# A change to a kernel

A Trainium2 kernel in raw Bass. Each change is traced through the code before it is run; then its result is given, and at the end why.

## The inputs

The reference program's inputs, by name, type and shape:

~~~text
L0_attn_a_x: float32 [2, 1024, 128]
L0_attn_a_Wq: float32 [128, 128]
L0_attn_a_Wk: float32 [128, 128]
L0_attn_a_Wv: float32 [128, 128]
L0_attn_a_Wo: float32 [128, 128]
L0_attn_b_fwd_a_logit: float32 [128]
L0_attn_b_fwd_Wx: float32 [128, 128]
L0_attn_b_fwd_bx: float32 [128]
L0_attn_b_fwd_Wgx: float32 [128, 128]
L0_attn_b_fwd_bgx: float32 [128]
L0_attn_b_fwd_Wga: float32 [128, 128]
L0_attn_b_fwd_bga: float32 [128]
L0_attn_b_fwd_Wo: float32 [128, 128]
L0_attn_b_fwd_bo: float32 [128]
L0_attn_b_bwd_a_logit: float32 [128]
L0_attn_b_bwd_Wx: float32 [128, 128]
L0_attn_b_bwd_bx: float32 [128]
L0_attn_b_bwd_Wgx: float32 [128, 128]
L0_attn_b_bwd_bgx: float32 [128]
L0_attn_b_bwd_Wga: float32 [128, 128]
L0_attn_b_bwd_bga: float32 [128]
L0_attn_b_bwd_Wo: float32 [128, 128]
L0_attn_b_bwd_bo: float32 [128]
L0_attn_b_ld_W: float32 [128, 128]
L0_attn_b_ld_b: float32 [128]
L0_ffn_weight: float32 [128, 128]
L0_ffn_alpha: float32 [1]
L0_ffn_bias: float32 [128]
L1_attn_a_Wq: float32 [128, 128]
L1_attn_a_Wk: float32 [128, 128]
L1_attn_a_Wv: float32 [128, 128]
L1_attn_a_Wo: float32 [128, 128]
L1_attn_a_bo: float32 [128]
L1_attn_b_W_query: float32 [16, 128, 8]
L1_attn_b_W_key: float32 [16, 128, 8]
L1_attn_b_W_val: float32 [16, 128, 8]
L1_attn_b_W_out: float32 [16, 8, 128]
L1_ffn_Wg: float32 [128, 8]
L1_ffn_We: float32 [128, 128]
L1_ffn_be: float32 [128]
~~~

## The kernel

This version passes the check below. Parts that the changes do not touch are left out, as marked.

~~~python
from contextlib import ExitStack
import numpy as np
import concourse.bass as bass
from concourse import mybir
ALU = mybir.AluOpType
ACT = mybir.ActivationFunctionType
AX = mybir.AxisListType
F32 = mybir.dt.float32
BF16 = mybir.dt.bfloat16
F16 = mybir.dt.float16
P = 128
B, S = 2, 1024
N = B * S
NC = N // 512
NT = N // P
H, D = 16, 8
# ... lines 17 to 19 left out
HALF = 16
QT = P - 1 - 2 * HALF
WT = -(-S // QT)
QW = WT * QT
KW = WT * P
PADW = HALF + QW + HALF + 3
E = 8
CAP = N // E
NEG = -1.0e30
UNITS = B * H
# ... lines 30 to 36 stand in the diff
RUN_LAYER = (1, 1, 2, 2, 2)
RUN_CHUNKS = ((0, 1), (2, 3), (0, 1), (2,), (3,))
# ... lines 39 to 43 left out
WG = ((0, 4), (4, 4), (8, 3))
# ... lines 45 to 50 left out
BI = {n: i for i, n in enumerate(B_NAMES)}
def build(nc, xT, weights, biases, wg, out, stages=8):
    with ExitStack() as ctx:
        def sb(name, shape, dt=F32):
# ... lines 55 to 66 stand in the diff
        wide = ctx.enter_context(nc.psum_tensor("wide", [P, 6, 512], F32))
        def bk(i):
            return wide[:, i, :] if i < 6 else bank[i - 6][:, :]
        x = sb("x", [P, N])
        xcsq = sb("xcsq", [P, 2 * N])
        xc, sq = xcsq[:, 0:N], xcsq[:, N:2 * N]
        xp = sb("xp", [P, B, PADW])
# ... lines 74 to 76 left out
        ident = sb("ident", [P, P])
# ... lines 78 to 86 left out
        hmask = sb("hmask", [P, H])
# ... lines 88 to 97 left out
        eas = sb("eas", [P, 4])
# ... lines 99 to 116 stand in the diff
        res = sb("res", [P, 3, 512])
        ln_std_s, ln_rstd_s = xc[:, 0:512], xc[:, 512:1024]
        KQs = sb("KQs", [P, PAIRS * B * QW], BF16)
        qopw = KQs[:, :].rearrange("p (n c) -> p n c", n=PAIRS)
        qop = KQs[:, 0:PAIRS * N].rearrange("p (n c) -> p n c", n=PAIRS)
        nmf = sb("nmf", [P, 4, 4])
# ... lines 123 to 136 stand in the diff
        o0s = sb("o0s", [H, B, D + 1])
        z0 = sb("z0", [H, B, H, D])
        q0x = sb("q0x", [H, B, 3])
        q0o = sb("q0o", [P, B])
# ... lines 141 to 147 stand in the diff
        moh = sb("moh", [P, NT * E])
# ... lines 149 to 156 left out
        q0_const = sem("q0_const")
# ... lines 158 to 167 left out
        win_first, win_ready = sem("win_first"), sem("win_ready")
# ... lines 169 to 175 stand in the diff
        ws_ready, ws_exp = sem("ws_ready"), sem("ws_exp")
        wv_done = sem("wv_done")
# ... lines 178 to 185 stand in the diff
        nm_out = [sem(f"nm_out{i}") for i in range(4)]
# ... lines 187 to 204 left out
        c_first, c_second, c_third = sem("c_first"), sem("c_second"), sem("c_third")
# ... lines 206 to 220 left out
        QCH = ((0, 5), (5, 5), (10, 1))
        def chunks():
            for b in range(B):
# ... lines 224 to 230 stand in the diff
        QK_W = B * (len(QCH) + len(WG))
        FULL_CHUNKS = [(i, 2 * b + y) for b in range(B) for i in "kqv" for y in range(2)]
        CBUF = 3
        def halves(layer):
            m = 8 * (layer - 1)
# ... lines 236 to 243 stand in the diff
        def place(i):
            blk, h = i % SLOTS // H, i % H
# ... lines 246 to 258 left out
        START = (4 * 35, 4 * 67, 4 * 99, 4 * 115, 4 * ALL_SLOTS)
# ... lines 260 to 266 stand in the diff
                    if name == "we1" and len(RUN_CHUNKS[r]) == 1:
                        continue
                    if tick - START[r] == TICK[name] and (r < 2 or TICK[name] <= TICK["add"]):
# ... lines 270 to 294 left out
        def _(sp):
            for c in range(NC):
                sp.dma_start(xch(x, c), xT[:, 512 * c:512 * c + 512]).then_inc(x_loaded, 16)
                sp.wait_ge(x_loaded, 16 * (c + 1))
# ... lines 299 to 329 stand in the diff
                    rows = mw_dram[u, 0:2 * WT, 0:QT].rearrange("(a y) q -> a y q", a=2)
                    sp.dma_start(qopw[r + KR:r + KR + 2, p, QW * b:QW * b + QW].rearrange("a (y q) -> a y q", q=QT),
                                 rows).then_inc(nm_in[u % 8], 16)
# ... lines 333 to 337 left out
                def batch_in(b):
                    for j in range(4):
# ... lines 340 to 392 stand in the diff
                    sp.wait_ge(nm_out[j % 4], 16 * (j // 4 + 1))
                    at, o = S * b + 512 * y, 8 * (i % 2)
                    sp.dma_start(qop[r + KR:r + KR + 2, p, at:at + 512],
# ... lines 396 to 404 left out
                def block_in(blk):
                    for j in range(4):
                        sp.wait_ge(o_out[j], 16 * (UNITS + H * (blk + 1)) // 4)
# ... lines 408 to 456 stand in the diff
                heads_out(ALL_SLOTS - 1)
# ... lines 458 to 463 left out
        def _(pool):
            n = [0]
            def step(ins):
                n[0] += 1
                ins.then_inc(c_steps, 1)
                pool.wait_ge(c_steps, n[0])
# ... lines 470 to 483 left out
            pool.memset(onesb[:, :], 1.0).then_inc(ones_rows, 1)
            step(pool.memset(V[:, :, :, D:D + 1], 1.0))
            step(pool.memset(hmask[:, :], 1.0))
            select(hmask[:, :], ALU.is_ge, 0.0, 0, [[-D, H]], 1)
# ... lines 488 to 494 stand in the diff
            select(identb[:, :], ALU.not_equal, 1.0, 0, [[-1, P]], 1)
            step(pool.memset(maskq[:, :, :], 0.0))
            select(maskq[:, :, 0:P - 1], ALU.is_ge, NEG, 0, [[0, WT], [1, P - 1]], -1)
# ... lines 498 to 515 left out
            select(sel[:, :, :], ALU.is_ge, 0.0, 0, [[P, 4], [1, P]], -D)
            select(sel[:, :, :], ALU.is_ge, 0.0, D - 1, [[-P, 4], [-1, P]], D)
            step(pool.memset(selw[:, :, :], 0.0))
# ... lines 519 to 524 stand in the diff
                if j >= 4:
# ... lines 526 to 528 left out
                pool.tensor_tensor(second, nm, first, ALU.subtract).then_inc(nm_split, 1)
# ... lines 530 to 532 left out
            if nst > 0:
                for u in range(UNITS):
                    pool.wait_ge(wx_read, len(WG) * (u + 1))
                    split_shift(u, nmw[0:QT, u % 4, :], QT, u, 0)
            def recurrent():
# ... lines 538 to 540 left out
                for n in range(2 * NC):
                    pool.wait_ge(r_decay, n + 1)
                    a = rb[:, 1, 512 * n:512 * n + 512]
                    pool.tensor_tensor(rc[:, 512 * n:512 * n + 512], a, a, ALU.mult).then_inc(r_square, 1)
                for i, (d, c) in enumerate(ORDER):
                    if c >= 2:
# ... lines 547 to 550 left out
                        pool.tensor_tensor(g, g, rc[:, 512 * n:512 * n + 512], ALU.mult).then_inc(r_drive, 1)
            for t in range(1, 5):
# ... lines 553 to 558 stand in the diff
                    for c in RUN_CHUNKS[r]:
                        pool.tensor_tensor(xch(sq, c), xch(xc, c), xch(xc, c), ALU.mult).then_inc(c_square, 1)
# ... lines 561 to 564 left out
                if name[0:4] == "part":
# ... lines 566 to 575 stand in the diff
                if n >= AHEAD - 1:
# ... lines 577 to 583 left out
        def _(pe):
            def mm(o, l, r, start=True, stop=True, **kw):
                return nc.tensor.matmul(o, l, r, start=start, stop=stop, **kw)
# ... lines 587 to 645 left out
            def project_window():
# ... lines 647 to 649 left out
                for n, (kind, b, mov, cols, at) in enumerate(chunks()):
                    if n >= CBUF:
# ... lines 652 to 654 left out
                        else:
                            pe.wait_ge(residue, count)
                    if kind == "k" and at == 0:
                        pe.wait_ge(win_first, b + 1)
                        pe.wait_ge(win_ready, b + 1)
# ... lines 660 to 666 stand in the diff
                        m += 1
                        free.append((kind, m))
                    ins.then_inc(proj_mm, 1)
            def project_full(layer):
                done = []
                for n, (kind, c, m) in enumerate(halves(layer)):
                    if n >= CBUF:
                        was, count = done[n - CBUF]
                        if was == "v":
                            pe.wait_ge(fp_v, count)
# ... lines 677 to 679 left out
                    o, wn = bk(4 + n % CBUF), w("w%s%d" % (kind, layer))
# ... lines 681 to 688 left out
            def zero_scores(b):
                if b:
# ... lines 691 to 706 stand in the diff
                for b in range(B):
                    for t in range(WT):
                        ins = mm(bk(7)[0:H, 160 * b:160 * b + H * (D + 1)], s0t[:, b, t, :],
# ... lines 710 to 718 left out
            def keep_busy(count, o):
                cols = maskk[:, :, :].rearrange("p t k -> p (t k)")[:, 0:512]
                for _ in range(count):
                    mm(o, identb[:, :], cols)
            def windowed_attention():
# ... lines 724 to 736 stand in the diff
                       maskq[0:QT, t:t + k, :].rearrange("p t k -> p (t k)"))
# ... lines 738 to 745 left out
                def mask_scores(u, g):
                    n = len(WG) * u + g
# ... lines 748 to 753 stand in the diff
# ... lines 754 to 819 left out
            def spread_means():
                pe.wait_ge(xn_ready, NC * 5)
                pe.wait_ge(mt_add, 4)
                for c in range(NC):
                    for g in range(4):
                        ins = mm(bk(g)[:, P * c:P * c + P], rowsel[32 * g:32 * g + 32, :],
# ... lines 826 to 833 stand in the diff
# ... lines 834 to 839 left out
                def maximum(i, c, half):
                    n = m_index[i, c]
# ... lines 842 to 848 stand in the diff
                    k0 = S * b + 512 * half
                    ins = mm(wide[:, 2 * (n % 2) + half, :], qop[r:r + KR, p, q0:q0 + P], kop[r:r + KR, p, k0:k0 + 512])
                    if half:
                        ins.then_inc(mx_ready, 1)
                def scores(i, t):
# ... lines 854 to 857 left out
                    mm(score_entry(s_index[i, t]), kop[r:r + KR + 2, p, k0:k0 + P],
                       qop[r:r + KR + 2, p, q0:q0 + 512]).then_inc(sc_ready, 1)
# ... lines 860 to 873 left out
                def chain(r, name):
                    chunks, layer = RUN_CHUNKS[r], RUN_LAYER[r]
# ... lines 876 to 933 left out
                    if name in ("v0", "v1"):
# ... lines 935 to 938 left out
# ... lines 939 to 950 stand in the diff
# ... lines 951 to 1049 left out
        def _(act):
            def fn(o, i, f, **kw):
                return nc.scalar.activation(o, i, f, **kw)
# ... lines 1053 to 1082 left out
                root(3)
# ... lines 1084 to 1090 stand in the diff
                    fn(o, r, ACT.Copy).then_inc(part2, 1)
                before = None
                m = 0
                for n, (kind, b, _, cols, at) in enumerate(chunks()):
                    src = bk(n % CBUF)[:, 0:cols]
                    act.wait_ge(proj_mm, n + 1)
                    if kind == "v":
# ... lines 1098 to 1123 stand in the diff
                    act.wait_ge(fp_mm, n + 1)
                    src = bk(4 + n % CBUF)
                    if kind == "v":
                        fn(V[:, 4 * c:4 * c + 4, :, 0:D], src.rearrange("p (t h d) -> p t h d", h=H, d=D),
# ... lines 1128 to 1154 stand in the diff
                    act.wait_ge(ws_ready, n + 1)
# ... lines 1156 to 1159 left out
                def values_out(u):
# ... lines 1161 to 1163 left out
                    fn(ow[:, u % 4, :], bk(6 + u % 2)[:, 0:OW], ACT.Copy).then_inc(pv_evac, 1)
# ... lines 1165 to 1170 left out
            def full_attentions():
# ... lines 1172 to 1183 left out
                def chain(r, name):
# ... lines 1185 to 1194 left out
                    if name == "exp":
                        act.wait_ge(mx_read, m_index[r, "logits"] + 1)
                        v = me[:, ts, :]
                        fn(v, v, ACT.Exp).then_inc(c_exp, 1)
                    if name in ("we0", "we1"):
# ... lines 1200 to 1203 left out
                        fn(mgb[:, 512 * j:512 * j + 512], bk(4 + e % 3), ACT.Identity, bias=bcol("be")).then_inc(sc_exp, 1)
# ... lines 1205 to 1213 stand in the diff
                        fn(V[:, t0:t0 + 4, :, 0:D], bk(4 + e % 3).rearrange("p (t h d) -> p t h d", h=H, d=D),
                           ACT.Copy).then_inc(sc_exp, 1)
# ... lines 1216 to 1271 left out
        def _(dve):
            def tt(o, a, b, op):
                return nc.vector.tensor_tensor(o, a, b, op)
# ... lines 1275 to 1314 left out
            def ternary():
                dve.wait_ge(tw_sum, 1)
                nc.vector.tensor_scalar(ts_[:, 1:2], bk(6)[:, 400:401], 1.0 / (P * P), 0.7,
                                        ALU.mult, ALU.mult).then_inc(tw, 1)
                dve.wait_ge(tw, 2)
                nc.vector.tensor_scalar(ts_[:, 2:3], ts_[:, 1:2], -1.0, None, ALU.mult).then_inc(tw, 1)
                dve.wait_ge(tw, 3)
                nc.vector.tensor_scalar(tg[:, 0, :], w("tern"), ts_[:, 1:2], bcol("alpha"), ALU.is_gt, ALU.mult)
                nc.vector.tensor_scalar(tg[:, 1, :], w("tern"), ts_[:, 2:3], bcol("alpha"), ALU.is_lt,
                                        ALU.mult).then_inc(tw, 1)
                dve.wait_ge(tw, 4)
                tt(tern[:, :], tg[:, 0, :], tg[:, 1, :], ALU.subtract).then_inc(tw, 1)
# ... lines 1327 to 1363 stand in the diff
                        k = int(kind == "q")
# ... lines 1365 to 1380 stand in the diff
                for t in range(0, WT, 5):
                    c = min(5 * QT, S - t * QT)
# ... lines 1383 to 1388 left out
                nc.vector.tensor_scalar(s0s[:, b, 1:2], s0s[:, b, 0:1], -SCALE, None, ALU.mult).then_inc(g0v, 1)
# ... lines 1390 to 1457 left out
            def true_x():
                dve.wait_ge(mt_spread, 1)
                dve.wait_ge(b_sum, 1)
                for c in range(NC):
                    v = quarters(xch(x, c))
                    nc.vector.scalar_tensor_tensor(v, wide[:, 0:4, P * c:P * c + P], bmean[:, 0:1], v, ALU.add,
                                                   ALU.add).then_inc(x_out, 1)
            def full_attentions():
# ... lines 1466 to 1483 left out
                def chain(r, name):
# ... lines 1485 to 1532 left out
                    if name == "count":
                        before = wide[:, k, 0:tiles * E].rearrange("p (t e) -> p t e", e=E)
# ... lines 1535 to 1546 left out
                    if name == "gate":
                        dve.wait_ge(sc_exp, s_index[r, "we%d" % (len(chunks) - 1)] + 1)
                        v = mgb[:, 0:P * tiles]
                        tt(xc[:, span], both, v, ALU.mult).then_inc(mx_read, 1)
                    if name == "add" and r == LAST:
                        dve.wait_ge(mx_read, m_index[r, "gate"] + 1)
                        tt(x[:, span], x[:, span], xc[:, span], ALU.add).then_inc(c_x, 1)
                    if name in ("k0", "k1", "q0", "q1"):
                        q, j = int(name[0] == "q"), int(name[1])
                        m = 4 * r + 2 * q + j
# ... lines 1557 to 1563 stand in the diff
                        maximum(i, c)
# ... lines 1565 to 1597 left out
            def recurrent():
# ... lines 1599 to 1619 left out
                for i, (d, c) in enumerate(ORDER[0:NC]):
                    at = 512 * (NC * d + c)
# ... lines 1622 to 1640 left out
            for stage in range(5):
# ... lines 1642 to 1649 left out
                    ffn(stage // 2)
# ... lines 1651 to 1658 stand in the diff
    from concourse.bass_utils import run_bass_kernel_spmd
    a = {k: np.asarray(v) for k, v in inputs.items()}
    def rows(name):
# ... lines 1662 to 1685 left out
~~~

## The check

Each version is built for the chip and then run in the instruction-level simulator with its race detector on. The run must end, and the outputs must be finite and agree with the reference within bounds. A version can fail by a data race, a semaphore race, a deadlock, NaN or inf, wrong values, a read of memory that it has not written, or a refusal by the build. The simulator fills memory that was never written with NaN and refuses most reads of bytes that still belong to an earlier tile.

## Change 1, to the kernel above

~~~diff
--- before.py
+++ after.py
@@ -30,7 +30,9 @@
 KT = S // P
 PAIRS = H // 2
 KR = 48
-ROW_PARTS = ((2, 1, 0, 1, 0, 0), (0, 1, 2, 0, 1, 0))
+BLOCK = ((1, 2, 3), (2, 1, 0))
+AGAIN = (0, 3)
+PRODUCTS = ((3, 2), (2, 2), (2, 1), (1, 2), (1, 1), (1, 0))
 GROUPS = 4
 SLOTS = 4 * H
 ALL_SLOTS = 2 * SLOTS
@@ -55,12 +57,8 @@
             return ctx.enter_context(nc.sbuf_tensor(name, shape, dt))
         def sem(name):
             return ctx.enter_context(nc.semaphore(name))
-        qw_dram = nc.dram_tensor("qw_dram", (KR, H, B * QW), BF16).ap()
-        kw_dram = nc.dram_tensor("kw_dram", (KR + 2, H, B * KW), BF16).ap()
         mw_dram = nc.dram_tensor("mw_dram", (UNITS, 32, P), BF16).ap()
         ow_dram = nc.dram_tensor("ow_dram", (B, H, 32, 4 * OW), F32).ap()
-        qf_dram = nc.dram_tensor("qf_dram", (KR, H, N), BF16).ap()
-        kf_dram = nc.dram_tensor("kf_dram", (KR + 2, H, N), BF16).ap()
         m_dram = nc.dram_tensor("m_dram", (ALL_SLOTS // 2, 32, P), BF16).ap()
         o_dram = nc.dram_tensor("o_dram", (8, H, 32, 4, P), F32).ap()
         bank = [ctx.enter_context(nc.psum_tensor(f"bank{i}", [P, 512], F32)) for i in range(2)]
@@ -99,18 +97,19 @@
         big = sb("big", [P, 7 * N])
         V = sb("V", [P, B * WT, H, D + 1])
         aT = sq
-        xwin = xcsq[:, 0:B * KW].rearrange("p (b t k) -> p b t k", b=B, t=WT)
-        scr = sb("scr", [P, B * KW + 3 * (KW + QW) // 2 + 1])
-        kf = scr[:, 0:B * KW]
-        partw = scr[:, B * KW:].bitcast(BF16)
-        partk = partw[:, 0:3 * KW].rearrange("p (n c) -> p n c", n=3)
-        partq = partw[:, 3 * KW:3 * (KW + QW)].rearrange("p (n c) -> p n c", n=3)
+        xwin = [xcsq[:, o:o + KW].rearrange("p (t k) -> p t k", t=WT) for o in (0, 2 * N - KW)]
+        scr = sb("scr", [P, 6496])
         ptw = scr[:, 0:4 * QW].rearrange("p (n c) -> p n c", n=4)
         ow = scr[:, 4 * QW:4 * QW + 4 * OW].rearrange("p (n c) -> p n c", n=4)
-        kopw = big[:, 0:PAIRS * B * KW // 2].bitcast(BF16).rearrange("p (n c) -> p n c", n=PAIRS)
+        o = PAIRS * B * KW // 2
+        kopw = big[:, 0:o].bitcast(BF16).rearrange("p (n c) -> p n c", n=PAIRS)
+        def blocks(t, at, cols):
+            return t[:, at:at + 2 * cols].bitcast(BF16).rearrange("p (n c) -> p n c", n=4)
+        partk = [blocks(scr, 0, KW), blocks(big, o, KW)]
+        partq = [blocks(scr, 2 * KW, QW), blocks(xcsq, 0, QW)]
         kop = big[:, 0:4 * N].bitcast(BF16).rearrange("p (n c) -> p n c", n=PAIRS)
         ptf = big[:, 4 * N:6 * N].rearrange("p (n c) -> p n c", n=PTS)
-        partf = scr[:, 0:3072].bitcast(BF16).rearrange("p (n i c) -> p n i c", n=2, i=3)
+        partf = [[blocks(t, 2 * S * i, S) for i in range(2)] for t in (scr, xcsq)]
         of = big[:, 6 * N:6 * N + 512].rearrange("p (n c) -> p n c", n=4)
         denf = big[0:4 * H, 6 * N + 512:6 * N + 1024].rearrange("p (n c) -> p n c", n=4)
         rdenf = big[0:4 * H, 6 * N + 1024:6 * N + 1536].rearrange("p (n c) -> p n c", n=4)
@@ -123,14 +122,13 @@
         nms = sb("nms", [P, 4, 32], BF16)
         nmt = sb("nmt", [P, 4, 32], BF16)
         nmw = sb("nmw", [P, 4, WT])
-        onesb = sb("onesb", [P, 2 * H * B * KW // P], BF16)
+        onesb = sb("onesb", [P // 2, PAIRS * B * KW // 64], BF16)
         sel = sb("sel", [4 * H, 4, P])
         selw = sb("selw", [P, 8, P])
         denw = sb("denw", [P, B, P])
-        q0f = sb("q0f", [P, B])
-        q0m = sb("q0m", [P, B, H])
-        o = PAIRS * B * KW // 2
-        s0 = big[0:H, o:o + B * WT * P].rearrange("p (b t k) -> p b t k", b=B, t=WT)
+        q0f = sb("q0f", [P, B, 3])
+        q0m = sb("q0m", [P, B, 3, H], BF16)
+        s0 = [t[0:H, o - KW:o].rearrange("p (t k) -> p t k", t=WT) for t, o in ((scr, 6496), (xcsq, 2 * N))]
         s0s = sb("s0s", [H, B, 4])
         s0t = sb("s0t", [P, B, WT, H])
         o0 = sb("o0", [H, B, H, D + 1])
@@ -141,7 +139,7 @@
         rg = big[:, 0:3 * N].rearrange("p (n t) -> p n t", n=3)
         rb = big[:, 3 * N:7 * N].rearrange("p (n t) -> p n t", n=2)
         rc = xcsq
-        mgb = scr[:, 3072:3072 + S]
+        mgb = scr[:, 4 * S:5 * S]
         lns = sb("lns", [P, 2, NT])
         me = sb("me", [P, NT, E])
         mw = sb("mw", [P, NT, E])
@@ -169,7 +167,7 @@
         proj_mm = sem("proj_mm")
         part1, residue = sem("part1"), sem("residue")
         part2, part3, part_v = sem("part2"), sem("part3"), sem("part_v")
-        partw_out = [sem(f"partw_out{i}") for i in range(2)]
+        q0_parts = sem("q0_parts")
         q0_max = sem("q0_max")
         op_in = [sem(f"op_in{i}") for i in range(4 * GROUPS)]
         wx_ready, wx_read = sem("wx_ready"), sem("wx_read")
@@ -178,8 +176,8 @@
         w_den, w_in, w_rden = sem("w_den"), sem("w_in"), sem("w_rden")
         fp_mm, fp_first, fp_res = sem("fp_mm"), sem("fp_first"), sem("fp_res")
         fp_second, fp_third, fp_v = sem("fp_second"), sem("fp_third"), sem("fp_v")
-        part_out = [sem(f"part_out{i}") for i in range(2)]
-        ones_rows, ones_out = sem("ones_rows"), sem("ones_out")
+        fp_again, c_again = sem("fp_again"), sem("c_again")
+        ones_rows, ones_in = sem("ones_rows"), sem("ones_in")
         sc_ready, sc_exp = sem("sc_ready"), sem("sc_exp")
         mx_ready, mx_read = sem("mx_ready"), sem("mx_read")
         nm_first, nm_split, nm_turned = sem("nm_first"), sem("nm_split"), sem("nm_turned")
@@ -224,7 +222,7 @@
                 for t, n in QCH:
                     yield "q", b, xp[:, b, HALF + t * QT:HALF + (t + n) * QT], n * QT, t * QT
                 for t, n in WG:
-                    yield "k", b, xwin[:, b, t:t + n, :], n * P, t * P
+                    yield "k", b, xwin[b][:, t:t + n, :], n * P, t * P
                 for t, n in WG:
                     yield "v", b, None, n * P, b * WT + t
         CHUNKS_W = B * (len(QCH) + 2 * len(WG))
@@ -236,8 +234,7 @@
             for i, c in FULL_CHUNKS:
                 yield i, c, m
                 m += i != "v"
-        LOADS_W = {2: 4, 6: 5, 10: 6, 14: 7}
-        LOADS = {1: 2, 5: 3, 9: 4, 13: 5, 17: 6, 21: 7}
+        HEADS = [4 * g + odd + 2 * j for g in range(H // 4) for odd in range(2) for j in range(2)]
         def place_w(u):
             b, h = u // H, u % H
             return b, h // 2, 64 * (h % 2), h
@@ -260,7 +257,7 @@
         LAST = RUNS - 1
         END = START[LAST] + TICK["add"] + 1
         FILL = {"sel": 26, "wo": 3, "mean1": 3, "var1": 6, "norm1": 4, "logits": 3, "gate": 8}
-        STORE, LOAD = 17, (21, 23, 25, 27)
+        LOAD = 19
         def steps_at(tick):
             for r in range(RUNS):
                 for name in TICK:
@@ -299,31 +296,25 @@
             sp.dma_start(W[:, :, :], weights).then_inc(w_loaded, 16)
             sp.dma_start(bias[:, :], biases).then_inc(w_loaded, 16)
             sp.dma_start(wgs[:, :], wg).then_inc(w_loaded, 16)
+            def ones_rows_in(t):
+                cols = t.shape[1] * t.shape[2] // 64
+                for r in (KR, KR + 1, 64 + KR, 64 + KR + 1):
+                    row = t[r:r + 1, :, :].rearrange("r n c -> r (n c)").rearrange("r (a c) -> r a c", c=cols)
+                    sp.dma_start(row, onesb[:, 0:cols]).then_inc(ones_in, 16)
+            def rows_in(dst, r, k, h, src, signal):
+                for a in range(2):
+                    o = a if k else 1 - a
+                    sp.dma_start(dst[r + KR // 2 * a:r + KR // 2 * (a + 1)], src[D * h:D * h + D, o:o + 3, :]).then_inc(signal, 16)
             sp.wait_ge(ones_rows, 1)
-            for dram in (kw_dram, kf_dram):
-                cols = dram.shape[2] * H * 2 // P
-                sp.dma_start(dram[KR:KR + 2, :, :].rearrange("r h c -> (r h c)").rearrange("(p c) -> p c", c=cols),
-                             onesb[:, 0:cols]).then_inc(ones_out, 16)
+            ones_rows_in(kopw)
             def turned(s, dst):
                 sp.wait_ge(nm_turned, s + 1)
                 sp.dma_start(dst.rearrange("j (g q) -> g j q", g=4), nmt[:, s % 4, :]).then_inc(nm_out[s % 4], 16)
             def windowed_attention():
-                def store(b, k):
-                    sp.wait_ge(part3, 2 * len(WG) * b + len(WG) * (2 - k))
-                    for j, i in enumerate(ROW_PARTS[k]):
-                        if k:
-                            dst, src = qw_dram[j * D:j * D + D, :, QW * b:QW * b + QW], partq[:, i, :]
-                        else:
-                            dst, src = kw_dram[j * D:j * D + D, :, KW * b:KW * b + KW], partk[:, i, :]
-                        sp.dma_start(dst.rearrange("d h c -> h d c"), src).then_inc(partw_out[k], 16)
-                def load_group(g):
-                    b, p0 = g // 4, g % 4 * 2
-                    for odd in range(2):
-                        r, h = 64 * odd, slice(2 * p0 + odd, 2 * p0 + 4, 2)
-                        sp.dma_start(kopw[r:r + KR + 2, p0:p0 + 2, KW * b:KW * b + KW],
-                                     kw_dram[:, h, KW * b:KW * b + KW]).then_inc(op_in[2 * g + odd], 16)
-                        sp.dma_start(qopw[r:r + KR, p0:p0 + 2, QW * b:QW * b + QW],
-                                     qw_dram[:, h, QW * b:QW * b + QW]).then_inc(op_in[2 * g + odd], 16)
+                def load_head(b, h):
+                    p, r, s = h // 2, 64 * (h % 2), op_in[2 * (4 * b + h // 4) + h % 2]
+                    rows_in(kopw[:, p, KW * b:KW * b + KW], r, 0, h, partk[b], s)
+                    rows_in(qopw[:, p, QW * b:QW * b + QW], r, 1, h, partq[b], s)
                 def shift(u):
                     b, p, r, h = place_w(u)
                     sp.wait_ge(nm_out[u % 4], 16 * (u // 4 + 1))
@@ -340,53 +331,38 @@
                         sp.wait_ge(o_out[j], 16 * H * (b + 1) // 4)
                     sp.dma_start(denw[:, b, :], ow_dram[b, :, D, 0:S].rearrange("h (g q) -> h g q", g=8)).then_inc(w_den, 16)
                     sp.dma_start(aT[:, S * b:S * b + S], ow_dram[b, :, 0:D, 0:S]).then_inc(w_in, 16)
-                for b in range(B):
-                    for k in (1, 0):
-                        store(b, k)
-                    if b == 0:
-                        sp.wait_ge(ones_out, 32)
-                        for k in range(2):
-                            sp.wait_ge(partw_out[k], 96)
-                        load_group(0)
-                        load_group(1)
-                for k in range(2):
-                    sp.wait_ge(partw_out[k], 96 * B)
+                sp.wait_ge(part3, 2 * len(WG))
+                for h in HEADS[0:H // 2]:
+                    load_head(0, h)
                 sp.wait_ge(win_const, 1)
                 for u in range(AHEAD_W - 1):
+                    for h in HEADS[H // 2 + 2 * u:H // 2 + 2 * u + 2]:
+                        load_head(0, h)
                     turned(u, mw_dram[u, :, :])
                     if u:
                         shift(u - 1)
-                    if u == 1:
-                        load_group(2)
-                load_group(3)
+                sp.wait_ge(part3, QK_W)
                 for u in range(UNITS):
                     if u + AHEAD_W - 1 < UNITS:
                         turned(u + AHEAD_W - 1, mw_dram[u + AHEAD_W - 1, :, :])
                     if u + AHEAD_W - 2 < UNITS:
                         shift(u + AHEAD_W - 2)
-                    if u in LOADS_W:
-                        load_group(LOADS_W[u])
+                    if u < H + 3 and u % 6 != 5:
+                        load_head(1, HEADS[u - (u + 1) // 6])
                     if u > 1:
                         heads_out(u - 2)
                         if u == H + 3:
+                            for j in range(2 * GROUPS, 4 * GROUPS):
+                                sp.wait_ge(op_in[j], 128)
                             batch_in(0)
                 heads_out(UNITS - 2)
                 heads_out(UNITS - 1)
                 batch_in(1)
-            def store_full(k, b, j):
-                dst = (qf_dram if k else kf_dram)[j * D:j * D + D, :, S * b:S * b + S].rearrange("d h c -> h d c")
-                sp.dma_start(dst, partf[:, k, ROW_PARTS[k][j], :]).then_inc(part_out[k], 16)
-            def load_full(b, k, odd, p0, p1, group):
-                dst, src, rows = (qop, qf_dram, KR) if k else (kop, kf_dram, KR + 2)
-                r = 64 * odd
-                sp.dma_start(dst[r:r + rows, p0:p1, S * b:S * b + S],
-                             src[:, 2 * p0 + odd:2 * p1:2, S * b:S * b + S]).then_inc(op_in[group], 16)
+            def load_full(b, h, parts):
+                p, r, s = h // 2, 64 * (h % 2), op_in[2 * (GROUPS * b + h // 4) + h % 2]
+                for k, t in enumerate((kop, qop)):
+                    rows_in(t[:, p, S * b:S * b + S], r, k, h, parts[k], s)
             def full_attentions():
-                def load_group(g):
-                    b, p0 = g // GROUPS, g % GROUPS * 2
-                    for odd in range(2):
-                        for k in range(2):
-                            load_full(b, k, odd, p0, p0 + 2, 2 * g + odd)
                 def shift(i):
                     s, j = UNITS + i, UNITS + i // 2
                     b, y, p, r, h = place(i)
@@ -408,49 +384,45 @@
                     sp.dma_start(denf[:, blk % 4, :], o_dram[blk, :, D, :, :].rearrange("h c q -> c h q")).then_inc(o_den, 16)
                     at = 512 * (blk % 4)
                     sp.dma_start(aT[:, at:at + 512], o_dram[blk, :, 0:D, :, :].rearrange("h r c q -> h r (c q)")).then_inc(o_in[blk % 4], 16)
-                def store_parts(r, k, j):
-                    if j == 0:
-                        sp.wait_ge(c_third, 4 * r + 2 * k + 2)
-                    store_full(k, r % 2, j)
-                def load_batch(r, g):
-                    if g == 0:
-                        for k in range(2):
-                            sp.wait_ge(part_out[k], 96 * (3 + r))
+                def load_batch(r, n):
+                    if n == 0:
+                        sp.wait_ge(c_third, 4 * r + 4)
+                        sp.wait_ge(c_again, 4 * r + 4)
                         sp.wait_ge(sc_exp, s_index[ALL_SLOTS // 4 * (r + 1) - 1, KT - 1] + 1)
-                    load_group(GROUPS * (r % 2) + g)
+                    load_full(r, HEADS[n], partf[0])
                 def result_out(r):
                     for j, c in enumerate(RUN_CHUNKS[r]):
                         sp.wait_ge(c_x, summed(r) + j + 1)
                         sp.dma_start(out[:, 512 * c:512 * c + 512], x[:, 512 * c:512 * c + 512]).then_inc(stored, 16)
-                for b in range(B):
-                    for k in range(2):
-                        sp.wait_ge(fp_third, 4 * b + 2 * k + 2)
-                        for j in range(6):
-                            store_full(k, b, j)
-                    if b == 0:
-                        for k in range(2):
-                            sp.wait_ge(part_out[k], 96)
-                        load_group(0)
-                for k in range(2):
-                    sp.wait_ge(part_out[k], 96 * 2)
-                load_group(1)
+                sp.wait_ge(fp_first, 1)
+                ones_rows_in(kop)
+                sp.wait_ge(fp_third, 4)
+                sp.wait_ge(fp_again, 4)
+                for h in HEADS[0:H - 4]:
+                    load_full(0, h, partf[0])
                 pair(0)
                 for i in range(ALL_SLOTS):
                     if i % 2 == 0 and i + 2 < ALL_SLOTS:
                         pair(i + 2)
-                    if i in LOADS:
-                        load_group(LOADS[i])
+                    if i < 4:
+                        load_full(0, HEADS[H - 4 + i], partf[0])
+                    if i == 4:
+                        sp.wait_ge(fp_third, 8)
+                        sp.wait_ge(fp_again, 8)
+                    if 4 <= i < 16:
+                        for h in HEADS[4 * (i - 4) // 3:4 * (i - 3) // 3]:
+                            load_full(1, h, partf[1])
                     if i:
                         heads_out(i - 1)
                     if i % H == 1 and i > H:
+                        if i == H + 1:
+                            for j in range(2 * GROUPS, 4 * GROUPS):
+                                sp.wait_ge(op_in[j], 256)
                         block_in(i // H - 1)
                     for r in range(2):
-                        o = i - START[r] // 4
-                        if STORE <= o < STORE + 4:
-                            for j in range(3):
-                                store_parts(r, (o - STORE) // 2, (o - STORE) % 2 * 3 + j)
-                        if o in LOAD:
-                            load_batch(r, LOAD.index(o))
+                        o = i - START[r] // 4 - LOAD
+                        if 0 <= o < H:
+                            load_batch(r, o)
                     for r in (2, 3):
                         if i == START[r] // 4 + TICK["add"] // 4 + 2:
                             result_out(r)
@@ -488,7 +460,7 @@
             select(hmask[:, :], ALU.is_ge, 0.0, D - 1, [[D, H]], -1)
             step(pool.memset(hmaskT[:, :, :], 1.0))
             select(hmaskT[:, :, :], ALU.is_equal, 0.0, 0, [[-1, H], [0, D + 1]], 1)
-            step(pool.memset(s0[:, :, :, :], 0.0))
+            step(pool.memset(s0[0][:, :, :], 0.0))
             pool.drain().then_inc(q0_const, 1)
             step(pool.memset(nms[:, :, :], 0.0))
             step(pool.memset(identb[:, :], 0.0))
@@ -519,6 +491,8 @@
             select(selw[:, :, :].rearrange("p g (h d) -> p g h d", d=D), ALU.not_equal, 1.0, 0,
                    [[-1, 8], [-8, H], [0, D]], 1)
             pool.drain().then_inc(moe_const, 1)
+            pool.wait_ge(proj_mm, CHUNKS_W)
+            pool.memset(s0[1][:, :, :], 0.0).then_inc(q0_const, 1)
             def split_shift(s, nm, rows, j, at):
                 n = nm.shape[1]
                 first, second = nms[0:rows, j % 4, at:at + n], nms[0:rows, j % 4, at + n:at + 2 * n]
@@ -553,6 +527,12 @@
                 add_means(t)
                 if t == 2:
                     recurrent()
+            for i, c, m in halves(1):
+                if i != "v":
+                    q, at = int(i == "q"), 512 * (c % 2)
+                    o = partf[c // 2][q][:, :, at:at + 512]
+                    pool.wait_ge(fp_first, m + 1)
+                    pool.tensor_copy(o[:, AGAIN[q], :], o[:, BLOCK[q][0], :]).then_inc(fp_again, 1)
             def chain(r, name):
                 if name in ("square1", "square2") and r != LAST:
                     pool.wait_ge(mx_read, m_index[r, "mean" + name[-1]] + 1)
@@ -566,10 +546,12 @@
                     k, j = int(name[5] == "q"), int(name[6])
                     m = 4 * r + 2 * k + j
                     pool.wait_ge(mx_read, m_index[r, name[5:7]] + 1)
-                    o = partf[:, k, :, 512 * j:512 * j + 512]
-                    pool.tensor_copy(o[:, 1, :], res[:, m % 3, :]).then_inc(c_second, 1)
+                    o = partf[0][k][:, :, 512 * j:512 * j + 512]
+                    pool.tensor_copy(o[:, BLOCK[k][1], :], res[:, m % 3, :]).then_inc(c_second, 1)
+                    pool.tensor_copy(o[:, AGAIN[k], :], o[:, BLOCK[k][0], :]).then_inc(c_again, 1)
                     pool.wait_ge(c_second, m + 1)
-                    pool.tensor_tensor(o[:, 2, :], res[:, m % 3, :], o[:, 1, :], ALU.subtract).then_inc(c_third, 1)
+                    pool.tensor_tensor(o[:, BLOCK[k][2], :], res[:, m % 3, :], o[:, BLOCK[k][1], :],
+                                       ALU.subtract).then_inc(c_third, 1)
             for n in range(ALL_SLOTS):
                 pool.wait_ge(mx_read, m_index[n, 3] + 1)
                 split_shift(UNITS + n, nmf[:, n % 4, :], P, UNITS + n // 2, 8 * (1 - n % 2))
@@ -660,7 +642,7 @@
                     wn = w("w%s0" % kind)
                     if kind == "v":
                         for t in range(at, at + cols // P):
-                            ins = mm(bk(n % CBUF)[:, (t - at) * P:(t - at + 1) * P], xwin[:, t // WT, t % WT, :], wn)
+                            ins = mm(bk(n % CBUF)[:, (t - at) * P:(t - at + 1) * P], xwin[t // WT][:, t % WT, :], wn)
                         free.append(("v", n - m + 1))
                     else:
                         ins = mm(bk(n % CBUF)[:, 0:cols], wn, mov)
@@ -691,16 +673,17 @@
                     pe.wait_ge(g0a, 1)
                 for t in range(0, WT, 5):
                     k = min(5, WT - t)
-                    cols = kf[:, b * KW + t * P:b * KW + (t + k) * P].rearrange("p (t k) -> p t k", k=P)
-                    ins = mm(bk(3 + t // 5)[0:H, 0:k * QT].rearrange("p (t k) -> p t k", k=QT),
-                             q0m[:, b, :], cols[:, :, HALF:HALF + QT])
+                    o = bk(3 + t // 5)[0:H, 0:k * QT].rearrange("p (t k) -> p t k", k=QT)
+                    for n, (i, j) in enumerate(PRODUCTS):
+                        cols = partk[b][:, i, t * P:(t + k) * P].rearrange("p (t k) -> p t k", k=P)
+                        ins = mm(o, q0m[:, b, j, :], cols[:, :, HALF:HALF + QT], start=(n == 0), stop=(n == 5))
                 ins.then_inc(g0, 1)
             def zero_turn():
                 pe.wait_ge(g0a, 2)
                 for b in range(B):
                     for t in range(WT):
                         ins = nc.tensor.transpose(bk(6)[:, (b * WT + t) * H:(b * WT + t + 1) * H],
-                                                  s0[:, b, t, :], ident[0:H, 0:H])
+                                                  s0[b][:, t, :], ident[0:H, 0:H])
                 ins.then_inc(g0, 1)
             def zero_values():
                 pe.wait_ge(g0v, 4)
@@ -724,13 +707,12 @@
                 pe.wait_ge(part3, QK_W)
                 pe.wait_ge(part_v, CHUNKS_W - QK_W)
                 pe.wait_ge(win_const, 1)
-                keep_busy(2, bk(6))
-                keep_busy(20, bk(7))
+                keep_busy(8, bk(7))
                 def mask_maximum(u, g):
                     n = len(WG) * u + g
                     t, k = WG[g]
                     if g == 0 and u % H % 4 < 2:
-                        pe.wait_ge(op_in[2 * (4 * (u // H) + u % H // 4) + u % 2], 32)
+                        pe.wait_ge(op_in[2 * (4 * (u // H) + u % H // 4) + u % 2], 128)
                     if n >= 3:
                         pe.wait_ge(wx_read, n - 2)
                     mm(bk(g)[0:QT, 0:k * P], identb[0:QT, 0:QT],
@@ -748,6 +730,7 @@
                     t, k = WG[g]
                     if u == 0:
                         pe.wait_ge(g0a, 2)
+                        pe.wait_ge(ones_in, 64)
                     if g == 0:
                         pe.wait_ge(nm_in[u % 8], 16 * (u // 8 + 1))
                     if n >= 3:
@@ -826,8 +809,6 @@
                                  mrow[32 * g:32 * g + 32, P * c:P * c + P])
                 ins.then_inc(mt_spread, 1)
             def full_attentions():
-                pe.wait_ge(fp_res, 8)
-                pe.wait_ge(fp_v, NC)
                 pe.wait_ge(x_out, NC)
                 def entry(n):
                     if n >= 2:
@@ -842,7 +823,7 @@
                     b, y, p, r, h = place(i ^ 1)
                     if c == 0 and half == 0:
                         if y == 0 and h % 4 < 2:
-                            pe.wait_ge(op_in[2 * (GROUPS * b + h // 4) + h % 2], 32 * (2 + i // SLOTS))
+                            pe.wait_ge(op_in[2 * (GROUPS * b + h // 4) + h % 2], 128 * (2 + i // SLOTS))
                     if half == 0:
                         entry(n)
                     q0 = S * b + 512 * y + P * c
@@ -939,12 +920,14 @@
                         ins.then_inc(sc_ready, 1)
                     if name in M_STEPS:
                         ins.then_inc(mx_ready, 1)
-                keep_busy(24, bk(7))
                 for i in range(AHEAD):
                     for c in range(4):
                         for half in range(2):
                             maximum(i, c, half)
                         keep_busy(2, bk(7))
+                pe.wait_ge(fp_res, 8)
+                pe.wait_ge(fp_v, NC)
+                pe.wait_ge(ones_in, 128)
                 for tick in range(END):
                     i, c = tick // 4, tick % 4
                     if i < ALL_SLOTS:
@@ -1084,7 +1067,7 @@
             def project_window():
                 act.wait_ge(xn_ready, NC)
                 for b in range(B):
-                    act.copy(xwin[:, b, :, P - 1:P],
+                    act.copy(xwin[b][:, :, P - 1:P],
                              xp[:, b, HALF:HALF + 1].unsqueeze(1).broadcast_to((P, WT, 1))).then_inc(win_first, 1)
                 def second(m, r, o):
                     act.wait_ge(residue, m + 1)
@@ -1098,26 +1081,19 @@
                         fn(V[:, at:at + cols // P, :, 0:D], src.rearrange("p (t h d) -> p t h d", h=H, d=D),
                            ACT.Copy).then_inc(part_v, 1)
                     else:
-                        if b and at == 0:
-                            act.wait_ge(partw_out[int(kind == "q")], 96)
-                        if kind == "k":
-                            o = partk[:, :, at:at + cols]
-                            fn(kf[:, b * KW + at:b * KW + at + cols], src, ACT.Copy)
-                        else:
-                            o = partq[:, :, at:at + cols]
-                            if at == 0:
-                                fn(q0f[:, b:b + 1], src[:, 0:1], ACT.Copy)
-                        fn(o[:, 0, :], src, ACT.Copy).then_inc(part1, 1)
+                        k = int(kind == "q")
+                        o = (partk, partq)[k][b][:, :, at:at + cols]
+                        fn(o[:, BLOCK[k][0], :], src, ACT.Copy).then_inc(part1, 1)
                     if before:
                         second(*before)
                         before = None
                     if kind != "v":
-                        before = m, res[:, m % CBUF, 0:cols], o[:, 1, :]
+                        before = m, res[:, m % CBUF, 0:cols], o[:, BLOCK[k][1], :]
                         m += 1
             def project_full(layer):
                 def second(k, c, m):
                     act.wait_ge(fp_res, m + 1)
-                    fn(partf[:, k, 1, 512 * (c % 2):512 * (c % 2) + 512], res[:, m % 3, :],
+                    fn(partf[c // 2][k][:, BLOCK[k][1], 512 * (c % 2):512 * (c % 2) + 512], res[:, m % 3, :],
                        ACT.Copy).then_inc(fp_second, 1)
                 before = None
                 for n, (kind, c, m) in enumerate(halves(layer), 3 * NC * (layer - 1)):
@@ -1128,27 +1104,27 @@
                            ACT.Copy).then_inc(fp_v, 1)
                     else:
                         k = int(kind == "q")
-                        if c == 2:
-                            act.wait_ge(part_out[k], 96 * (2 * layer - 1))
-                        fn(partf[:, k, 0, 512 * (c % 2):512 * (c % 2) + 512], src, ACT.Copy).then_inc(fp_first, 1)
+                        fn(partf[c // 2][k][:, BLOCK[k][0], 512 * (c % 2):512 * (c % 2) + 512], src,
+                           ACT.Copy).then_inc(fp_first, 1)
                     if before:
                         second(*before)
                     before = (k, c, m) if kind != "v" else None
             def query_zero():
+                act.wait_ge(q0_const, 2)
                 for b in range(B):
                     act.wait_ge(g0v, 2 + b)
                     for t in range(0, WT, 5):
                         k = min(5, WT - t)
                         n = min(k * QT, S - t * QT)
                         src = bk(3 + t // 5)[0:H, 0:n]
-                        dst = s0[:, b, t:t + k, HALF:HALF + QT] if n == k * QT else s0[:, b, t, HALF:HALF + n]
+                        dst = s0[b][:, t:t + k, HALF:HALF + QT] if n == k * QT else s0[b][:, t, HALF:HALF + n]
                         if n == k * QT:
                             src = src.rearrange("p (t k) -> p t k", k=QT)
                         ins = fn(dst, src, ACT.Exp, bias=s0s[:, b, 1:2], scale=SCALE)
                     ins.then_inc(g0a, 1)
             def windowed_attention():
-                for k in range(2):
-                    act.wait_ge(partw_out[k], 96 * B)
+                for j in range(2 * GROUPS):
+                    act.wait_ge(op_in[j], 128)
                 def weights(u, g):
                     n = len(WG) * u + g
                     t, k = WG[g]
@@ -1205,9 +1181,8 @@
                     if name in ("k0", "k1", "q0", "q1"):
                         n, k, j = m_index[r, name], int(name[0] == "q"), int(name[1])
                         act.wait_ge(mx_ready, n + 1)
-                        if j == 0:
-                            act.wait_ge(part_out[k], 96 * (2 + r))
-                        fn(partf[:, k, 0, 512 * j:512 * j + 512], wide[:, 2 * (n % 2), :], ACT.Copy).then_inc(c_first, 1)
+                        fn(partf[0][k][:, BLOCK[k][0], 512 * j:512 * j + 512], wide[:, 2 * (n % 2), :],
+                           ACT.Copy).then_inc(c_first, 1)
                     if name in ("v0", "v1"):
                         e, t0 = s_index[r, name], 4 * chunks[int(name[1])]
                         act.wait_ge(sc_ready, e + 1)
@@ -1327,37 +1302,39 @@
             def project_window():
                 def windows(b):
                     over = P - 1 - QT
-                    nc.vector.tensor_copy(xwin[:, b, :, 0:QT], xp[:, b, 0:QW].rearrange("p (t k) -> p t k", k=QT))
-                    nc.vector.tensor_copy(xwin[:, b, 0:WT - 1, QT:P - 1],
+                    nc.vector.tensor_copy(xwin[b][:, :, 0:QT], xp[:, b, 0:QW].rearrange("p (t k) -> p t k", k=QT))
+                    nc.vector.tensor_copy(xwin[b][:, 0:WT - 1, QT:P - 1],
                                           xp[:, b, QT:QW].rearrange("p (t k) -> p t k", k=QT)[:, :, 0:over])
-                    nc.vector.tensor_copy(xwin[:, b, WT - 1, QT:P - 1], xp[:, b, QW:QW + over]).then_inc(win_ready, 1)
+                    nc.vector.tensor_copy(xwin[b][:, WT - 1, QT:P - 1], xp[:, b, QW:QW + over]).then_inc(win_ready, 1)
                 dve.wait_ge(xn_ready, NC)
                 windows(0)
-                def third(m, r, o):
+                def third(m, r, o, k):
+                    nc.vector.tensor_copy(o[:, AGAIN[k], :], o[:, BLOCK[k][0], :])
                     dve.wait_ge(part2, m + 1)
-                    tt(o[:, 2, :], r, o[:, 1, :], ALU.subtract).then_inc(part3, 1)
+                    tt(o[:, BLOCK[k][2], :], r, o[:, BLOCK[k][1], :], ALU.subtract).then_inc(part3, 1)
                 before = None
                 m = 0
                 for n, (kind, b, _, cols, at) in enumerate(chunks()):
                     if kind == "v" and b == 0 and at == 0:
                         windows(1)
                     if kind != "v":
-                        o, r = (partk if kind == "k" else partq)[:, :, at:at + cols], res[:, m % CBUF, 0:cols]
+                        q = int(kind == "q")
+                        o, r = (partk, partq)[q][b][:, :, at:at + cols], res[:, m % CBUF, 0:cols]
                         dve.wait_ge(part1, m + 1)
                         if m >= CBUF:
                             dve.wait_ge(part3, m - CBUF + 1)
-                        tt(r, bk(n % CBUF)[:, 0:cols], o[:, 0, :], ALU.subtract).then_inc(residue, 1)
+                        tt(r, bk(n % CBUF)[:, 0:cols], o[:, BLOCK[q][0], :], ALU.subtract).then_inc(residue, 1)
                     if before:
                         third(*before)
                         before = None
                     if kind != "v":
-                        before = m, r, o
+                        before = m, r, o, q
                         m += 1
             def project_full(layer):
                 def third(k, c, m):
                     dve.wait_ge(fp_second, m + 1)
-                    o = partf[:, k, :, 512 * (c % 2):512 * (c % 2) + 512]
-                    tt(o[:, 2, :], res[:, m % 3, :], o[:, 1, :], ALU.subtract).then_inc(fp_third, 1)
+                    o = partf[c // 2][k][:, :, 512 * (c % 2):512 * (c % 2) + 512]
+                    tt(o[:, BLOCK[k][2], :], res[:, m % 3, :], o[:, BLOCK[k][1], :], ALU.subtract).then_inc(fp_third, 1)
                 before = None
                 for n, (kind, c, m) in enumerate(halves(layer), 3 * NC * (layer - 1)):
                     if kind != "v":
@@ -1365,16 +1342,22 @@
                         dve.wait_ge(fp_first, m + 1)
                         if m % 8 >= 3:
                             dve.wait_ge(fp_third, m - 2)
-                        tt(res[:, m % 3, :], bk(4 + n % CBUF), partf[:, k, 0, 512 * (c % 2):512 * (c % 2) + 512],
+                        tt(res[:, m % 3, :], bk(4 + n % CBUF),
+                           partf[c // 2][k][:, BLOCK[k][0], 512 * (c % 2):512 * (c % 2) + 512],
                            ALU.subtract).then_inc(fp_res, 1)
                     if before:
                         third(*before)
                     before = (k, c, m) if kind != "v" else None
             def zero_heads():
-                dve.wait_ge(part1, QK_W)
+                dve.wait_ge(part3, QK_W)
                 dve.wait_ge(q0_const, 1)
                 for b in range(B):
-                    ins = nc.vector.tensor_scalar(q0m[:, b, :], hmask[:, :], q0f[:, b:b + 1], None, ALU.mult)
+                    ins = nc.vector.tensor_copy(q0f[:, b, :], partq[b][:, 0:3, 0])
+                ins.then_inc(q0_parts, 1)
+                dve.wait_ge(q0_parts, 1)
+                for b in range(B):
+                    for i in range(3):
+                        ins = nc.vector.tensor_scalar(q0m[:, b, i, :], hmask[:, :], q0f[:, b, i:i + 1], None, ALU.mult)
                 ins.then_inc(g0v, 1)
             def zero_maximum(b):
                 dve.wait_ge(g0, b + 1)
@@ -1557,7 +1540,7 @@
                         dve.wait_ge(c_first, m + 1)
                         if m >= 3:
                             dve.wait_ge(c_third, m - 2)
-                        tt(res[:, m % 3, :], wide[:, k, :], partf[:, q, 0, 512 * j:512 * j + 512],
+                        tt(res[:, m % 3, :], wide[:, k, :], partf[0][q][:, BLOCK[q][0], 512 * j:512 * j + 512],
                            ALU.subtract).then_inc(mx_read, 1)
                 for i in range(AHEAD):
                     for c in range(4):
@@ -1651,8 +1634,8 @@
                 if stage == 2:
                     recurrent()
                 if stage == 4:
+                    true_x()
                     project_full(1)
-                    true_x()
                     full_attentions()
 def kernel(**inputs):
     import concourse.bacc as bacc
~~~

### Trace

1. Hunks in order.
 - Constants: ROW_PARTS goes; BLOCK, AGAIN, PRODUCTS come in.
 - DRAM staging tensors qw/kw/qf/kf are removed.
 - Buffers: xwin, partk, partq, partf, s0, mgb move inside xcsq, scr and big; onesb, q0f, q0m are reshaped.
 - Semaphores: partw_out, part_out, ones_out go; q0_parts, fp_again, c_again, ones_in come. LOADS tables give way to HEADS, STORE goes, LOAD is 19.
 - SP: operand rows are copied SBUF to SBUF per head; ones rows are written once; op_in counts become 128.
 - Pool: s0 memset split, new AGAIN copies. PE: six bf16 products for query zero, moved waits. ACT: block indices, waits replaced. DVE: AGAIN copies, q0f split, `true_x()` before `project_full(1)`.

2. Layout. QT=95, WT=11, QW=1045, KW=1408, N=2048.
 - scr: partk[0] 0:2816, partq[0] 2816:4906, s0[0] 5088:6496. The old formula gives 2816+3679+1=6496 too.
 - big: kopw 0:11264, partk[1] 11264:14080, inside 14336.
 - xcsq: xwin[0] 0:1408, xwin[1] 2688:4096, partq[1] 0:2090, s0[1] 2688:4096.
 - partf[0] is scr 0:4096, mgb 4096:5120, partf[1] all of xcsq.
 - onesb falls from 704 to 352 columns, so space shrinks overall.

3. Do the blocks produce the right products? Key blocks are [k1,k1,k2,k3], query blocks [q3,q2,q1,q1]. In `rows_in` the test is `o = a if k else 1 - a`. Keys: a=0 takes blocks 1..3 (k1,k2,k3), a=1 takes 0..2 (k1,k1,k2). Queries: a=0 takes q3,q2,q1, a=1 takes q2,q1,q1. The sums are k1q3, k2q2, k3q1, k1q2, k1q1, k2q1: six distinct products. Rows run d-major then part on both sides. PRODUCTS (key block, query part) gives k3q1, k2q1, k2q2, k1q1, k1q2, k1q3, the same set.

4. Is the DMA legal? Source `[8, 3, cols]` has partitions in dim 0 only and steps blocks along the free dimension; destination is 24 partitions. The Trainium skill's DMA page warns of later dims that step partitions, and none do. Differing ranks with equal element order already occur in `denw[:, b, :]` against "h g q". The ones rows: 8·2816/64=352, so [1,64,352] from [64,352]; for kop 8·2048/64=256, within onesb.

5. Counts. Each head makes four DMAs, 64 on op_in; a (group, parity) has two heads, 128. The windowed pass ends at 128, the first full pass at 256, the reload at 384: `128 * (2 + i // SLOTS)` fits. For b=1, u=0..18 without 5, 11, 17 gives 16 trips; indices are 0..4, 5..9, 10..14, then u=18 gives 15. Full batch 1: i=4 gives 0:1, i=6 gives 2:4, i=15 gives 14:16. The b=0 windowed tail loads two heads per trip over AHEAD_W-1 trips; all 16 heads need AHEAD_W=5, whose definition is left out.

6. partq[1] over xwin[0]: could ACT overwrite windows still in use? The b=1 q chunk follows b=0's k and v chunks in `chunks()`; ACT waits `proj_mm, n + 1`, and TensorE matmuls complete in program order. Closed. s0[1] over xwin[1]: Pool waits `proj_mm, CHUNKS_W`, then ACT waits `q0_const, 2`. Both increments come from Pool in order, so DVE's wait for 1 means the first. Closed.

7. Later reuse. ptw (scr 0:4180) covers partk[0] and partq[0]; ACT waits op_in 0..7 at 128. That wait now needs SP's prelude, whose `turned` waits on nm_turned; the printed `split_shift` feeding it is Pool work and no printed line makes it wait on ACT work behind that wait. aT begins at xcsq 2048 and partq[1] ends at 2090; `batch_in(0)` is preceded by waits for op_in 8..15 at 128. Closed.

8. Query zero. DVE waits part3 at QK_W, copies q0f, waits q0_parts, then builds q0m. PE's partk reads follow g0v, hence part3. Each AGAIN copy precedes the part3 instruction on DVE's FIFO, as the two copies before the one that signals win_ready do. It reads what ACT wrote under the part1 wait already passed. Closed.

9. Full projection. Pool's AGAIN copies wait `fp_first, m + 1`; SP waits fp_third and fp_again at 4, later 8; the order k0,k1,q0,q1 puts batch 0 in the first four. partf[1] overwrites xc and sq from n=6 on; PE there needs the result of n=3, which is DVE's fp_res and lies after DVE's normalisation and true_x. The kop ones rows follow fp_first, hence a stage 4 matmul behind the earlier PE readers of big. PE waits ones_in 128 before the ticks, after 64 was waited in the windowed pass. Closed on printed lines.

10. Removed part_out wait in ACT's chain. Run 0 overwrites partf[0] after PE's k matmul; PE's batch 0 maxima had waited 256 earlier. Run 1: run 0's loads are issued at i=35+19=54 to 69; slots 64..79 maxima wait 384 on all eight sets before run 1's later k steps, which start from tick 4 * 67 plus their TICK. Old STORE at 17, with queries at 19, agrees with LOAD=19, and c_third, c_again are both waited. Reload also waits sc_exp for slot 31 or 63. Closed, apart from unprinted ticks.

11. xc reuse by run 0 against partf[1] loads. SP at i=17 waits op_in 8..15 at 256 before `block_in(0)`; the run starts at 35 from those outputs. Closed.

12. DVE order: true_x now waits `mt_spread` before any fp_res. Could PE be stuck in project_full first? From n=3 PE waits on DVE's work for n=0, so spread_means must be issued before project_full on PE. The PE stage loop is left out. spread_means waits `xn_ready, NC * 5` itself, a wait that would add little behind a projection reading all those chunks; this fits an earlier place but does not prove it. mt_add 4 comes from Pool's add_means, ahead of Pool's fp_again loop, so Pool does not block it. Banks 0..3 (spread, maxima) and 4..6 (projection) are disjoint, so moving the fp_res wait below the maxima is safe; maxima wait x_out first.

13. Weighing: the layout, counts and removed waits all close on printed lines. The largest open risk is a deadlock from the true_x order, then AHEAD_W. The riskiest new access is partf[1] in xcsq against aT, closed by `sp.wait_ge(op_in[j], 256)`. The forecast is a pass.

Verdict before the run: it passes the check (chance of passing: 72 in 100).

### Result

The version passed the check. It also gave the right result on a Trainium2 chip.

## Why change 1 passed

A near version deadlocked:

~~~text
DeadlockException: Deadlock detected!
simulate(): machine quiescent with 7 timeline(s) still parked — deadlock:
  Core 0: SP waits for an instruction of its own.
  Core 0: SP is stuck at I-331 (EventSemaphore, just before kernel.py:332): op_in15 (Sem154) is 0 and must be >= 128. SP I-345 (DMACopy, kernel.py:307) would add 16, but comes 9 instructions after this wait, on the same engine; 23 more instructions would add to it.
  Core 0: PE is stuck at I-3935 (EventSemaphore, just before kernel.py:568): nm_in7 (Sem191) is 32 and must be >= 48. SP I-338 (DMACopy, kernel.py:322) would add 16, but comes 5 instructions after I-331, where SP is stuck; 17 more instructions would add to it.
[cut]
~~~

From that version to this one:

~~~diff
--- before.py
+++ after.py
@@ -348,6 +348,6 @@
                     if u + AHEAD_W - 2 < UNITS:
                         shift(u + AHEAD_W - 2)
-                    if u < 3 * H // 2 and u % 3 != 2:
-                        load_head(1, HEADS[u - u // 3])
+                    if u < H + 3 and u % 6 != 5:
+                        load_head(1, HEADS[u - (u + 1) // 6])
                     if u > 1:
                         heads_out(u - 2)
~~~

The place that could most easily have broken is SP waiting on its own loads. In `windowed_attention`, at `u == H + 3`, which is 19, SP runs `sp.wait_ge(op_in[j], 128)` for sets 8 to 15. Before `full_attentions`, where `load_full` raises them again, only `load_head` DMAs on SP raise those sets, so all of these must be issued before that trip's wait.

The line that keeps it right is `if u < H + 3 and u % 6 != 5:` with `HEADS[u - (u + 1) // 6]`. Trips 0 to 18, without 5, 11 and 17, give indices 0 to 15; the last is issued at 18.

The near version skips every third trip and runs to 22. Indices 14 and 15, heads 13 and 15, come at trips 21 and 22. Both signal `op_in[2 * (4 + 3) + 1]`, set 15. At trip 19 it is 0 and must be 128, as the message says, and its first increment, I-345, comes 9 instructions later on SP. PE then starves: its wait for `nm_in7` at 48 fits unit 23, whose shift also lies behind I-331.

The rule comes from the code and the message: a queue blocked on a semaphore cannot reach its own later increments.

The trace in hindsight. The forecast was right. Step 5 decided it: its trip list, with `then u=18 gives 15`, recounts correctly. Step 7 then cited the waits on sets 8 to 15 as protection for partq[1], but never set trip 18 against the wait at trip 19, so the self-wait on SP was closed only by implication. Step 7 overstates one overlap: by step 2's numbers `ptw` ends at column 4180, inside partq[0], which runs to 4906; `ow` begins there, so the conclusion stands. Steps 9 and 13 go too far in saying that their points close on printed lines.

Steps 9 and 12 rested on an unprinted wait for a non-value result in `project_full`; step 12 also on the unprinted PE stage order, step 5 on AHEAD_W and step 10 on TICK. The pass settles the doubt about `true_x` causing a deadlock. AHEAD_W of 5 fits the near message: shift(23) then falls at trip 20, after the blocked wait.

To carry over. When DMA loads are spread over the trips of a loop and the same queue later waits for their full count, list the trip of the last load for each semaphore and check that it is issued before that wait.
